# Moving the sum of squares of the W1/W2 expert weights from ScalarE to TensorE Gram matrices, with the schedule around it

A Trainium2 kernel in raw Bass, reviewed for correctness before it was run.

## The reference

~~~python
import numpy as np
import jax
import jax.numpy as jnp
def _softmax(x, axis=-1):
    return jax.nn.softmax(x, axis=axis)
def _gelu(x):
    return jax.nn.gelu(x, approximate=True)
def _silu(x):
    return jax.nn.silu(x)
def _sigmoid(x):
    return jax.nn.sigmoid(x)
def _layernorm(x, axis=-1, eps=1e-05):
    m = jnp.mean(x, axis=axis, keepdims=True)
    v = jnp.var(x, axis=axis, keepdims=True)
    return (x - m) / jnp.sqrt(v + eps)
def _scatter_add(tgt, idx, src, axis=0):
    return tgt.at[idx].add(src)
def _segment_sum(src, seg, n):
    return jax.ops.segment_sum(src, seg, n)
kernel_name = 'mk_xattn_ffn_d1_seqx_r4_f4103c'
def setup_inputs(seed: int=0):
    np.random.seed(seed)
    _w = jnp.asarray
    def _rec_inputs():
        import jax
        import jax.numpy as jnp
        _rk = jax.random.key(seed)
        x = -7.109e-05 + 0.9999 * jax.random.normal(jax.random.fold_in(_rk, 1), (4, 512, 512), jnp.float32)
        _lenS = 512 - jax.random.randint(jax.random.fold_in(_rk, 7), (4,), 0, max(1, 512 // 4) + 1, jnp.int32)
        _lenS2 = 512 - jax.random.randint(jax.random.fold_in(_rk, 8), (4,), 0, max(1, 512 // 4) + 1, jnp.int32)
        _ctx_512P = jax.random.normal(jax.random.fold_in(_rk, 11), (4, 16, 128), jnp.float32)
        _ctx_512c = jax.random.dirichlet(jax.random.fold_in(_rk, 511), 0.3 * jnp.ones((16,), jnp.float32), (4, 512))
        _ctx_512t = jnp.einsum('bsk,bkd->bsd', _ctx_512c, _ctx_512P)
        _ctx_512t = _ctx_512t * jax.lax.rsqrt(jnp.mean(jnp.square(_ctx_512t)) + 1e-12) * 0.953939
        ctx_512 = 2.81802e-05 + 1.00001 * (_ctx_512t + 0.3 * jax.random.normal(jax.random.fold_in(_rk, 611), (4, 512, 128), jnp.float32))
        return (x, ctx_512)
    x, ctx_512 = _rec_inputs()
    def _L0_xattn_setup():
        import jax, jax.numpy as jnp
        import numpy as np
        EPS = 1e-06
        IMAGE_DIMS = 512
        key = jax.random.key(seed)
        k1, k2, k3 = jax.random.split(key, 3)
        B, I, J, D = (16, 512, 512, 128)
        p = jax.random.normal(k1, (B, I, J), dtype=jnp.float32)
        k_v = jax.random.normal(k2, (B, J, D), dtype=jnp.float32)
        W_k = jax.random.normal(k3, (D, D), dtype=jnp.float32) * (1.0 / np.sqrt(D))
        b_k = jnp.zeros((D,), dtype=jnp.float32)
        ln_gamma = jnp.ones((J,), dtype=jnp.float32)
        ln_beta = jnp.zeros((J,), dtype=jnp.float32)
        return {'p': p, 'k_v': k_v, 'W_k': W_k, 'b_k': b_k, 'ln_gamma': ln_gamma, 'ln_beta': ln_beta}
    _L0_xattn_all = _L0_xattn_setup()
    _L0_xattn_in = {k: v for k, v in _L0_xattn_all.items() if k in ('W_k', 'b_k', 'ln_gamma', 'ln_beta')}
    del _L0_xattn_all
    def _L0_ffn_setup():
        import jax, jax.numpy as jnp
        import numpy as np
        TOP_K = 2
        key = jax.random.key(seed)
        ks = jax.random.split(key, 5)
        B, T, D, E, H = (4, 512, 512, 8, 352)
        s = 1.0 / np.sqrt(D)
        sh = 1.0 / np.sqrt(H)
        return {'x': jax.random.normal(ks[0], (B, T, D), dtype=jnp.float32), 'Wg': jax.random.normal(ks[1], (E, D), dtype=jnp.float32) * s, 'W1': jax.random.normal(ks[2], (E, H, D), dtype=jnp.float32) * s, 'W2': jax.random.normal(ks[3], (E, H, D), dtype=jnp.float32) * s, 'W3': jax.random.normal(ks[4], (E, D, H), dtype=jnp.float32) * sh}
    _L0_ffn_all = _L0_ffn_setup()
    _L0_ffn_in = {k: v for k, v in _L0_ffn_all.items() if k in ('Wg', 'W1', 'W2', 'W3')}
    del _L0_ffn_all
    return {'x': x, 'ctx_512': ctx_512, 'L0_xattn_W_k': _L0_xattn_in['W_k'], 'L0_xattn_b_k': _L0_xattn_in['b_k'], 'L0_xattn_ln_gamma': _L0_xattn_in['ln_gamma'], 'L0_xattn_ln_beta': _L0_xattn_in['ln_beta'], 'L0_ffn_Wg': _L0_ffn_in['Wg'], 'L0_ffn_W1': _L0_ffn_in['W1'], 'L0_ffn_W2': _L0_ffn_in['W2'], 'L0_ffn_W3': _L0_ffn_in['W3']}
def reference(x, ctx_512, L0_xattn_W_k, L0_xattn_b_k, L0_xattn_ln_gamma, L0_xattn_ln_beta, L0_ffn_Wg, L0_ffn_W1, L0_ffn_W2, L0_ffn_W3):
    import jax
    import jax.numpy as jnp
    def _L0_xattn_ref(p, k_v, W_k, b_k, ln_gamma, ln_beta):
        import jax, jax.numpy as jnp
        import numpy as np
        EPS = 1e-06
        IMAGE_DIMS = 512
        kv = k_v @ W_k.T + b_k
        out = jnp.einsum('bij,bjd->bid', p, kv)
        scale = IMAGE_DIMS ** (-0.5)
        sim = jnp.einsum('bid,bjd->bij', out, kv) * scale
        mu = jnp.mean(sim, axis=-1, keepdims=True)
        var = jnp.var(sim, axis=-1, keepdims=True)
        sim = (sim - mu) * jax.lax.rsqrt(var + EPS) * ln_gamma + ln_beta
        attn = jax.nn.softmax(sim, axis=-1)
        return attn
    def _L0_ffn_ref(x, Wg, W1, W2, W3):
        import jax, jax.numpy as jnp
        import numpy as np
        TOP_K = 2
        E = Wg.shape[0]
        scores = jnp.einsum('btd,ed->bte', x, Wg)
        topk_s, topk_i = jax.lax.top_k(scores, TOP_K)
        probs = jax.nn.softmax(topk_s, axis=-1)
        onehot = (topk_i[..., None] == jnp.arange(E)).astype(x.dtype)
        w = jnp.einsum('btk,btke->bte', probs, onehot)
        y = jnp.zeros_like(x)
        for e in range(E):
            h = jax.nn.silu(jnp.einsum('btd,hd->bth', x, W1[e])) * jnp.einsum('btd,hd->bth', x, W2[e])
            y = y + w[..., e:e + 1] * jnp.einsum('bth,dh->btd', h, W3[e])
        return y
    x = x + _L0_xattn_ref(_layernorm(x, axis=-1), ctx_512, L0_xattn_W_k, L0_xattn_b_k, L0_xattn_ln_gamma, L0_xattn_ln_beta)
    x = x + _L0_ffn_ref(_layernorm(x, axis=-1), L0_ffn_Wg, L0_ffn_W1, L0_ffn_W2, L0_ffn_W3)
    return x
_drawn_inputs = setup_inputs
def setup_inputs(seed=0):
    import zlib
    import numpy as np
    out = dict(_drawn_inputs(seed))
    spreads = {'L0_xattn_b_k': (0.0, 2.0),
     'L0_xattn_ln_gamma': (1.0, 0.6),
     'L0_xattn_ln_beta': (0.0, 2.0)}
    factors = {'ctx_512': 2.93, 'L0_xattn_W_k': 5.095}
    for name, (base, spread) in spreads.items():
        noise = np.random.default_rng([zlib.crc32(name.encode()), seed]).standard_normal(out[name].shape)
        drawn = base * np.exp(spread * noise) if base else spread * noise
        out[name] = jnp.asarray(drawn.astype(out[name].dtype))
    for name, factor in factors.items():
        out[name] = (out[name] * factor).astype(out[name].dtype)
    return out
~~~

## The kernel before

This version passed the check below.

Parts that the change does not touch are left out, as marked.

~~~python
from contextlib import ExitStack
import numpy as np
import concourse.bass as bass
from concourse import mybir
ALU = mybir.AluOpType
ACT = mybir.ActivationFunctionType
F32, F16, BF16, I32, U32 = mybir.dt.float32, mybir.dt.float16, mybir.dt.bfloat16, mybir.dt.int32, mybir.dt.uint32
AX = mybir.AxisListType
P = 128
B, N, D = 4, 512, 512
C = 128
E, H = 8, 352
T = B * N
TPB = N // P
G = T // P
DC = D // P
HCH = [(0, 128), (128, 128), (256, 96)]
HC = len(HCH)
TOPK = 2
NT = (TOPK * T + E * (P - 1)) // P
NQ = NT + 1
ROW = D + 4
XEPS, SEPS = 1e-5, 1e-6
NTHR = T // P
W12N, W3N = DC * 2 * H, HC * D
WH = W12N // 2
EARLY = 2
PLAIN = E
XAHEAD = 6
W3_ORDER = (4, 5, 6, 7, 0, 1, 2, 3)
W3_LOAD_SLOT = (8, 10, 11, 12, 13, 14, 15, 16)
W3_SQUARES = ((0,), (1,), (2,), (3,), (4,), (5, 6), (7,))
GROUPS = ((0, 4), (4, 4), (8, 4), (12, 3), (15, 1))
WARM_GATHER = 12
WARM_SLOT = 12
WARM_START = 48
NSCALE = 2.0 ** 10
WSCALE = 2.0 ** 15
def wait(eng, sem, value):
    if isinstance(value, int) and value <= 0:
        return
    eng.wait_ge(sem, value)
def build(nc, x, xT, ctxT, wkT, bk, gamma, beta, wgT, w12, w3, out):
    ctx = ExitStack()
    with ctx:
        def sb(name, shape, dt=F32):
            return ctx.enter_context(nc.sbuf_tensor(name, shape, dt))
        def sem(name):
            return ctx.enter_context(nc.semaphore(name))
        bank = [ctx.enter_context(nc.psum_tensor(f"bank{i}", [P, 512], F32)) for i in range(8)]
        n_table = nc.dram_tensor("n_table", [T, ROW], F32, kind="Internal").ap()
        Wp = sb("Wp", [P, (E + 1) * 2 * W12N], F16)
        W3 = sb("W3", [P, E * W3N])
        wst = [Wp[:, (e + 1) * 2 * W12N:(e + 2) * 2 * W12N].bitcast(F32) for e in range(E)]
        stage = sb("stage", [P, DC * N + T])
        w3p = [stage[:, o:o + W3N].bitcast(F16) for o in (0, DC * N)]
        xT_s = stage[:, 0:DC * N]
        ctx_s = stage[:, DC * N:DC * N + T]
        wjunk = Wp[:, 0:WH].bitcast(BF16)
        x_s = [W3[:, g * D:(g + 1) * D] if g < G - TPB else stage[:, DC * N + (g - G + TPB) * D:DC * N + (g - G + TPB + 1) * D]
               for g in range(G)]
        wk_s = sb("wk_s", [P, C])
        bk_s = sb("bk_s", [P, 1])
        wg_s = sb("wg_s", [P, DC, E])
        gam_s = sb("gam_s", [P, N])
        beta_s = sb("beta_s", [P, N])
        ng_s = sb("ng_s", [P, 3, ROW])
        kv_s = sb("kv_s", [P, N])
        kvg_s = sb("kvg_s", [P, N])
        kvj_s = sb("kvj_s", [P, TPB, C])
        G_s = sb("G_s", [P, C])
# ... lines 72 to 82 left out
        iota = sb("iota", [P, P])
        thr = sb("thr", [P, NTHR])
        tok1 = sb("tok1", [P, G])
        dump1 = sb("dump1", [P, 1])
        half = sb("half", [P, 1])
        inv_d = sb("inv_d", [P, 1])
        eps_x = sb("eps_x", [P, 1])
        spare_v = sb("spare_v", [1, 16])
        spare_a = sb("spare_a", [P, 2])
        spare_p = sb("spare_p", [1, 16])
        ones = sb("ones", [P, P])
        guard = sb("guard", [P, E])
        wsq = sb("wsq", [P, E, 2])
        wsum = sb("wsum", [P, E])
        wrs = sb("wrs", [P, E])
        wrec = sb("wrec", [P, E])
        wscale = sb("wscale", [P, E])
        winv = sb("winv", [P, E])
        winvh = sb("winvh", [P, E])
        w3sq = sb("w3sq", [P, E])
        w3sum = sb("w3sum", [P, E])
        w3rs = sb("w3rs", [P, E])
        w3sc = sb("w3sc", [P, E])
        w3rec = sb("w3rec", [P, E])
        yinv = sb("yinv", [P, E])
# ... lines 108 to 161 left out
        COLS = TPB * TOPK
# ... lines 163 to 174 left out
        wm = sb("wm", [P, 2])
        wsel = sb("wsel", [P, 2])
        wmul = sb("wmul", [P, 2])
        s_const = sem("s_const")
        s_key = sem("s_key")
        s_gam = sem("s_gam")
        s_cin = sem("s_cin")
        s_zst = sem("s_zst")
        s_xT = sem("s_xT")
        s_xl = [sem(f"s_xl{g}") for g in range(G)]
        s_w = [sem(f"s_wl{i}") for i in range(E)]
        s_w3 = [sem(f"s_w3_{i}") for i in range(E)]
        s_wq, s_wqp, s_wsum, s_wmax, s_wrs, s_wsc, s_wrec, s_winv = [
            sem(n) for n in ("s_wq", "s_wqp", "s_wsum", "s_wmax", "s_wrs", "s_wsc", "s_wrec", "s_winv")]
        s_hi, s_lo = sem("s_hi"), sem("s_lo")
        s_w3q, s_w3qp, s_w3s, s_w3r, s_w3sc, s_w3rec, s_yinv, s_yt = [
            sem(n) for n in ("s_w3q", "s_w3qp", "s_w3s", "s_w3r", "s_w3sc", "s_w3rec", "s_yinv", "s_yt")]
        s_w3h, s_w3l = sem("s_w3h"), sem("s_w3l")
        s_stn = [sem(f"s_stn{i}") for i in range(4)]
        s_wst = sem("s_wst")
        s_zr = sem("s_zr")
        s_ngam = sem("s_ngam")
        s_kvp, s_kv, s_kneg, s_kvc, s_kvjp, s_kvj = [sem(n) for n in ("s_kvp", "s_kv", "s_kneg", "s_kvc", "s_kvjp", "s_kvj")]
        s_Gp, s_G, s_op, s_o, s_ogp, s_prod, s_mp, s_msq, s_kvg = [
            sem(n) for n in ("s_Gp", "s_G", "s_op", "s_o", "s_ogp", "s_prod", "s_mp", "s_msq", "s_kvg")]
        s_dl, s_ed, s_wd, s_w1, s_w2, s_wi = [sem(n) for n in ("s_dl", "s_ed", "s_wd", "s_w1", "s_w2", "s_wi")]
# ... lines 201 to 214 left out
        NCONST = 20
# ... lines 216 to 296 left out
        def _(eng):
            eng.memset(ident[:, :], 0.0).then_inc(s_const, 1)
            eng.memset(below[:, :], 1.0).then_inc(s_const, 1)
            eng.memset(ones[:, :], 1.0).then_inc(s_const, 1)
            eng.memset(half[:, :], -0.5).then_inc(s_const, 1)
            eng.memset(inv_d[:, :], 1.0 / D).then_inc(s_const, 1)
            eng.memset(eps_x[:, :], XEPS).then_inc(s_const, 1)
            eng.memset(guard[:, :], 1e-30).then_inc(s_const, 1)
            eng.wait_ge(s_const, 7)
            eng.affine_select(out=ident[:, :], in_=ident[:, :], compare_op=ALU.not_equal, fill=1.0, base=0,
                              pattern=[[-1, P]], channel_multiplier=1).then_inc(s_const, 1)
            eng.affine_select(out=below[:, :], in_=below[:, :], compare_op=ALU.is_gt, fill=0.0, base=0,
                              pattern=[[1, P]], channel_multiplier=-1).then_inc(s_const, 1)
            eng.memset(ones16[:, :], 1.0).then_inc(s_const, 1)
            eng.memset(zero8[:, :], 0.0).then_inc(s_const, 1)
            for dst, step, n, first, mul in ((iota, 1, P, 0, 0), (thr, P, NTHR, 0, 0), (tok1, P, G, 1, 1), (dump1, 0, 1, T + 1, 1),
                                             (ecode, NTHR, E, 0, 0), (epart, 0, E, 0, 1)):
                eng.iota(dst[:, :], [[step, n]], base=first, channel_multiplier=mul,
                         allow_small_or_imprecise_dtypes=True).then_inc(s_const, 1)
            eng.memset(emask[:, :], 1.0).then_inc(s_const, 1)
            eng.wait_ge(s_const, 18)
# ... lines 318 to 322 left out
            def scale(b, i):
                g, k = g_of(b, i), i % 2
                eng.wait_ge(s_va, g + 1)
                wait(eng, s_T, g - 1)
                eng.tensor_tensor(alpha[:, k:k + 1], va[:, k:k + 1], half[:, :], ALU.pow).then_inc(s_al, 1)
            def norm(b, i):
                g, k = g_of(b, i), i % 2
                eng.wait_ge(s_sq, g + 1)
                eng.tensor_tensor(vd[:, k:k + 1], ssq[:, k:k + 1], inv_d[:, :], ALU.mult).then_inc(s_vd, 1)
                eng.wait_ge(s_vd, g + 1)
                eng.tensor_tensor(vr[:, k:k + 1], vd[:, k:k + 1], eps_x[:, :], ALU.add).then_inc(s_vr, 1)
                eng.wait_ge(s_vr, g + 1)
                wait(eng, s_n, g - 1)
                eng.tensor_tensor(rstd[:, k:k + 1], vr[:, k:k + 1], half[:, :], ALU.pow).then_inc(s_rs, 1)
                hold(eng, 0, (s_rs, g + 1), (s_stn[g % 4], 16 * (g // 4)), (s_nTp, g - 3))
                eng.tensor_scalar(n_t[g % 4], x_s[g], xneg[:, k:k + 1], rstd[:, k:k + 1], ALU.add, ALU.mult).then_inc(s_n, 1)
            def gamma_keys(b):
                eng.wait_ge(s_kvc, b + 1)
                wait(eng, s_ngam, 2)
                wait(eng, s_S, TPB * b)
                eng.tensor_tensor(kvg_s[:, :], kv_s[:, :], gam_s[:, :], ALU.mult).then_inc(s_kvg, 1)
            def slot(b, i):
                bn_, in_ = lead(b, i)
                if real(bn_):
                    scale(bn_, in_)
                n = TPB * (b + 1) + i - (TPB - 1)
                if n == 2 * E - 1:
                    eng.wait_ge(s_wmax, 1)
                    eng.tensor_tensor(wrs[:, :], wsum[:, :], half[:, 0:1].to_broadcast([P, E]), ALU.pow).then_inc(s_wrs, 1)
                b1, i1 = lag(b, i, 1)
                if real(b1):
                    norm(b1, i1)
                if i == 1 and real(b + 1):
                    gamma_keys(b + 1)
                if n == 17:
                    eng.wait_ge(s_mp, B)
                    eng.memset(zrow[:, :], 0.0).then_inc(s_zr, 1)
            gamma_keys(0)
            batches(slot)
            eng.wait_ge(s_idx, 1)
            for i in range(4):
                eng.wait_ge(s_stn[i], 16 * G // 4)
            eng.wait_ge(s_wst, 16 * B)
            eng.wait_ge(s_zst, 16)
            def gather(t):
# ... lines 368 to 379 left out
            for t in range(NT):
                gather(t + 3)
                if t == PLAIN - 2:
                    eng.wait_ge(s_w3s, 1)
                    eng.tensor_tensor(w3rs[:, :], w3sum[:, :], half[:, 0:1].to_broadcast([P, E]), ALU.pow).then_inc(s_w3r, 1)
                eng.wait_ge(s_y, t + 1)
                wait(eng, s_sct, 16 * t)
                eng.indirect_dma_start(out=out, out_offset=bass.IndirectOffsetOnAxis(ap=sidx[:, t:t + 1], axis=0),
                                       in_=ym[t % 2], in_offset=None, compute_op=ALU.add).then_inc(s_sct, 16)
        @block.scalar
        def _(eng):
            eng.wait_ge(s_const, 4)
            eng.activation(spare_a[:, 0:1], half[:, :], ACT.Exp)
            def kv_evac(b):
                eng.wait_ge(s_kvp, b + 1)
                wait(eng, s_kvg, b)
                wait(eng, s_kneg, b)
                eng.activation(kv_s[:, :], bank[0][:, :], ACT.Identity, bias=bk_s[:, 0:1], accum_out=ksum[:, 0:1]).then_inc(s_kv, 1)
            def kvj_evac(b):
                eng.wait_ge(s_kvjp, b + 1)
# ... lines 400 to 403 left out
                wait(eng, s_S, TPB * b)
                wait(eng, s_prod, b)
                eng.activation(oT_s[:, :], bank[1][:, :], ACT.Copy).then_inc(s_o, 1)
            def scaled(b, i):
                g, k = g_of(b, i), i % 2
                eng.wait_ge(s_S, g + 1)
                eng.wait_ge(s_al, g + 1)
                wait(eng, s_x1, g - 1)
                eng.activation(L_s[:, k, :], bank[2 + g % 3][:, :], ACT.Copy, scale=alpha[:, k:k + 1]).then_inc(s_T, 1)
            def slot(b, i):
                n = TPB * (b + 1) + i - (TPB - 1)
                weight_loads(n)
                weights(n)
                b3, i3 = lag(b, i, 3)
                if real(b3):
                    g = g_of(b3, i3)
                    eng.wait_ge(s_nTp, g + 1)
                    eng.wait_ge(s_scp, g + 1)
                    eng.activation(nT_s[:, i3 % 2, :], bank[6][:, :], ACT.Copy).then_inc(s_nT, 1)
                if i == 0 and real(b - 2):
                    router_exp(b - 2)
                if real(b):
                    g, k = g_of(b, i), i % 2
                    eng.wait_ge(s_L, g + 1)
                    wait(eng, s_ei, g - 1)
                    eng.activation(L_s[:, k, :], L_s[:, k, :], ACT.Exp, scale=-1.0, bias=lmin[:, k:k + 1],
                                   accum_out=esum[:, k:k + 1]).then_inc(s_E, 1)
                bn_, in_ = lead(b, i)
                if real(bn_):
# ... lines 433 to 436 left out
                if real(b1):
# ... lines 438 to 441 left out
                    eng.activation(junk[:, :], x_s[g], ACT.Square, bias=xneg[:, k:k + 1],
                                   accum_out=ssq[:, k:k + 1]).then_inc(s_sq, 1)
                if i == 3 and real(b + 2):
                    kv_evac(b + 2)
                if i == 0 and real(b + 1):
                    kvj_evac(b + 1)
                if n == 18:
                    w12_high(0, 0)
                    w12_high(0, 1)
            def w3_square(k):
                e = W3_ORDER[k]
                eng.wait_ge(s_w3[e], 16)
                wait(eng, s_w3q, k)
                eng.activation(w3junk, W3[:, e * W3N:(e + 1) * W3N], ACT.Square, accum_out=w3sq[:, e:e + 1]).then_inc(s_w3q, 1)
            def router_exp(b):
                eng.wait_ge(s_dl, b + 1)
                cols = bass.ds(b * TPB, TPB)
                eng.activation(edl[:, cols], dlt[:, cols], ACT.Exp).then_inc(s_ed, 1)
            def squares(k, h):
                eng.wait_ge(s_w[k], 16)
                wait(eng, s_wq, 2 * k + h)
                eng.activation(wjunk, wst[k][:, h * WH:(h + 1) * WH], ACT.Square,
                               accum_out=wsq[:, k, h:h + 1]).then_inc(s_wq, 1)
            def w12_high(k, h):
                if k >= E:
                    return
                eng.wait_ge(s_wsc, 1)
                wait(eng, s_lo, 2 * k - 1)
                eng.activation(Wp[:, 2 * k * W12N + h * WH:2 * k * W12N + (h + 1) * WH], wst[k][:, h * WH:(h + 1) * WH],
                               ACT.Copy, scale=wscale[:, k:k + 1]).then_inc(s_hi, 1)
            def weight_loads(n):
                if n == 0 or (n % 2 == 1 and 3 + n // 2 < E):
                    e = 2 if n == 0 else 3 + n // 2
                    eng.dma_start(wst[e], w12[e]).then_inc(s_w[e], 16)
                if n in W3_LOAD_SLOT:
                    e = W3_ORDER[W3_LOAD_SLOT.index(n)]
                    if e < TPB:
                        for g in range(e * W3N // D, (e + 1) * W3N // D):
                            eng.wait_ge(s_xl[g], 32)
                        eng.wait_ge(s_n, (e + 1) * W3N // D)
                    eng.dma_start(W3[:, e * W3N:(e + 1) * W3N], w3[e]).then_inc(s_w3[e], 16)
            def weights(n):
                if n // 2 + 1 < E:
                    squares(n // 2 + 1, n % 2)
            eng.wait_ge(s_key, 16 * 3)
            kv_evac(0)
            kvj_evac(0)
            o_evac(0)
            squares(0, 0)
            squares(0, 1)
            batches(slot)
            router_exp(B - 1)
            def mT_evac(t):
                if t < NT:
                    eng.wait_ge(s_mTp, t + 1)
                    wait(eng, s_bp, t - 1)
                    eng.activation(nTm[t % 2][:, 0:D], bank[5][:, :], ACT.Copy, scale=NSCALE).then_inc(s_mT, 1)
            def w3_high(t, e, c):
                if PLAIN <= t < NT:
                    wait(eng, s_yp, t - 1)
                    eng.activation(w3p[t % 2][:, c * D:(c + 1) * D], W3[:, bass.ds(e * W3N + c * D, D)], ACT.Copy,
                                   scale=w3sc[:, bass.ds(e, 1)]).then_inc(s_w3h, 1)
# ... lines 504 to 532 left out
            eng.wait_ge(s_et, 1)
            eng.wait_ge(s_tab, len(GROUPS))
            eng.wait_ge(s_winv, 2)
            for g in range(G - TPB, G):
                eng.wait_ge(s_xl[g], 32)
# ... lines 538 to 545 left out
        def _(eng):
            def centre_keys(b):
                eng.wait_ge(s_kv, b + 1)
                eng.tensor_scalar(kneg[:, :], ksum[:, :], -1.0 / N, None, ALU.mult).then_inc(s_kneg, 1)
                eng.wait_ge(s_kneg, b + 1)
                eng.tensor_scalar(kv_s[:, :], kv_s[:, :], kneg[:, 0:1], None, ALU.add).then_inc(s_kvc, 1)
# ... lines 552 to 575 left out
            def classes(q):
# ... lines 577 to 581 left out
                eng.tensor_tensor(oh[:, g0:g0 + m, :, :], wrow[:, g0:g0 + m, 2:4, None].to_broadcast([P, m, TOPK, E]),
                                  iota[:, None, None, 0:E].to_broadcast([P, m, TOPK, E]), ALU.is_equal).then_inc(s_oh, 1)
            def class_sums(q):
                g0, m = GROUPS[q]
                eng.wait_ge(s_oh, q + 1)
                with nc.allow_low_precision(reason="whole numbers up to 32"):
                    eng.tensor_reduce(csum[:, q, :], oh[:, 0:g0 + m, :, :].rearrange("p g k e -> p e (g k)"), AX.X, ALU.add).then_inc(s_cs, 1)
            def router(b):
                cols = bass.ds(b * TPB, TPB)
# ... lines 591 to 593 left out
            def places(q):
# ... lines 595 to 598 left out
                eng.tensor_tensor(pick[:, 0:m * TOPK, :].rearrange("p (g k) e -> p g k e", k=TOPK), oh[:, g0:g0 + m, :, :],
                                  bank[0][:, 0:m * E].rearrange("p (g e) -> p g e", e=E)[:, :, None, :].to_broadcast([P, m, TOPK, E]),
                                  ALU.mult).then_inc(s_pick, 1)
                eng.wait_ge(s_pick, q + 1)
                with nc.allow_low_precision(reason="whole numbers up to 16384"):
                    eng.tensor_reduce(posi[:, cols], pick[:, 0:m * TOPK, :], AX.X, ALU.add).then_inc(s_pos, 1)
                eng.wait_ge(s_pos, q + 1)
                eng.tensor_scalar(ri[:, cols], posi[:, cols], P - 1, None, ALU.bitwise_and).then_inc(s_rq, 1)
# ... lines 607 to 611 left out
            def columns(q):
# ... lines 613 to 617 left out
                eng.wait_ge(s_rqf, 2 * q + 1)
                eng.tensor_tensor(oh_r[:, a, :, ring], steps8[:, :, ring], rf[:, None, cols].to_broadcast(shape), ALU.is_equal).then_inc(s_ohp, 1)
                eng.wait_ge(s_rqf, 2 * q + 2)
                eng.tensor_tensor(oh_c[:, a, :, ring], steps8[:, :, ring], qf[:, None, cols].to_broadcast(shape), ALU.is_equal).then_inc(s_ohc, 1)
                eng.wait_ge(s_ohp, q + 1)
                eng.tensor_tensor(oh_r[:, a, :, ring], oh_r[:, a, :, ring],
                                  tok16[:, g0:g0 + m, :].rearrange("p g k -> p (g k)")[:, None, :].to_broadcast(shape), ALU.mult).then_inc(s_ohr, 1)
            def router_weights(b):
                cols = bass.ds(b * TPB, TPB)
                eng.wait_ge(s_ed, b + 1)
                eng.tensor_scalar(wden[:, cols], edl[:, cols], 1.0, None, ALU.add).then_inc(s_wd, 1)
                eng.wait_ge(s_wd, b + 1)
                w1 = wrow[:, cols, 0:1].rearrange("p g a -> p (g a)")
                w2 = wrow[:, cols, 1:2].rearrange("p g a -> p (g a)")
                eng.reciprocal(w1, wden[:, cols]).then_inc(s_w1, 1)
                eng.wait_ge(s_w1, b + 1)
                eng.tensor_tensor(w2, edl[:, cols], w1, ALU.mult).then_inc(s_w2, 1)
            def weight_sums():
                eng.wait_ge(s_wqp, 1)
                eng.tensor_reduce(wsum[:, :], bank[7][:, E:3 * E].rearrange("p (e h) -> p e h", h=2), AX.X, ALU.add).then_inc(s_wsum, 1)
                eng.wait_ge(s_wsum, 1)
                eng.tensor_tensor(wsum[:, :], wsum[:, :], guard[:, :], ALU.max).then_inc(s_wmax, 1)
            def weight_scale():
                eng.wait_ge(s_wrs, 1)
                eng.tensor_scalar(wscale[:, :], wrs[:, :], WSCALE, None, ALU.mult).then_inc(s_wsc, 1)
                eng.tensor_scalar(winvh[:, :], wrs[:, :], 2.0 ** 7 / (WSCALE * NSCALE), None, ALU.mult).then_inc(s_winv, 1)
                eng.reciprocal(wrec[:, :], wrs[:, :]).then_inc(s_wrec, 1)
                eng.wait_ge(s_wrec, 1)
                eng.tensor_scalar(winv[:, :], wrec[:, :], 1.0 / (WSCALE * NSCALE), None, ALU.mult).then_inc(s_winv, 1)
            def w12_low(k, h):
                if k >= E:
                    return
                eng.wait_ge(s_hi, 2 * k + h + 1)
                wait(eng, s_lo, 2 * k)
# ... lines 652 to 654 left out
                eng.scalar_tensor_tensor(low[:, cols], wst[k][:, cols], wscale[:, k:k + 1], high[:, cols],
                                         ALU.mult, ALU.subtract).then_inc(s_lo, 1)
            def slot(b, i):
                if i == 3 and real(b + 1):
                    square_in(b + 1)
                bn_, in_ = lead(b, i)
                if real(bn_):
                    x_stats(bn_, in_)
                    if i < TPB - 1:
                        scale_in(bn_, in_)
                if real(b):
                    g, k = g_of(b, i), i % 2
                    hold(eng, 4, (s_T, g + 1), (s_E, g - 1))
                    eng.tensor_tensor_reduce(L_s[:, k, :], L_s[:, k, :], beta_s[:, :], 1.0, 3.0e38, ALU.add, ALU.min,
                                             lmin[:, k:k + 1]).then_inc(s_L, 1)
                b1, i1 = lag(b, i, 1)
                if real(b1):
                    g, k = g_of(b1, i1), i1 % 2
                    eng.wait_ge(s_E, g + 1)
                    eng.reciprocal(einv[:, k:k + 1], esum[:, k:k + 1]).then_inc(s_ei, 1)
                    eng.wait_ge(s_ei, g + 1)
                    wait(eng, s_sq, g - 1)
                    wait(eng, s_n, g - 1)
                    eng.scalar_tensor_tensor(x_s[g], L_s[:, k, :], einv[:, k:k + 1], x_s[g], ALU.mult, ALU.add,
                                             accum_out=xsum[:, k:k + 1]).then_inc(s_x1, 1)
                    eng.wait_ge(s_x1, g + 1)
                    eng.tensor_scalar(xneg[:, k:k + 1], xsum[:, k:k + 1], -1.0 / D, None, ALU.mult).then_inc(s_xn, 1)
                if i == TPB - 1 and real(bn_):
                    mean_square(bn_)
                    scale_in(bn_, in_)
                if i == 2 and real(b + 1):
                    gram_copy(b + 1)
                n = TPB * (b + 1) + i - (TPB - 1)
                if n == 2 * E:
                    weight_scale()
                if i == 0 and real(b - 2):
                    router_weights(b - 2)
                if i == 3 and real(b + 2):
                    centre_keys(b + 2)
                if n == 20:
                    places(3)
                    columns(3)
                b3, i3 = lag(b, i, 4)
                if real(b3):
                    g = g_of(b3, i3)
                    eng.wait_ge(s_scp, g + 3)
                    eng.wait_ge(s_ti, g + 1)
                    eng.tensor_copy(sc[:, :], score_bank(g)[:, 0:E]).then_inc(s_sc, 1)
                    hold(eng, 5, (s_sc, g + 2))
                    eng.max(top[:, i3, :], sc[:, :]).then_inc(s_top, 1)
                    hold(eng, 6, (s_top, g + 1))
                    eng.max_index(topi[:, i3, :], top[:, i3, :], sc[:, :]).then_inc(s_ti, 1)
                    for q, (g0, m) in enumerate(GROUPS):
                        if g == g0 + m - 1:
                            classes(q)
                            if q + 1 < len(GROUPS):
                                class_sums(q)
                    if i3 == 3:
                        router(b3)
                if n == 2 * E - 2:
                    weight_sums()
                if i == 0 and 1 < b < B:
                    places(b - 2)
                if n == 18:
                    places(2)
                if n in (11, 14, 18):
                    columns((n - 11) // 3 if n < 18 else 2)
            eng.memset(spare_v[:, 12:13], 0.0).then_inc(s_scp, 1)
            eng.memset(spare_v[:, 13:14], 0.0).then_inc(s_scp, 1)
            eng.memset(spare_v[:, 14:15], 0.0).then_inc(s_sc, 1)
            eng.memset(spare_v[:, 15:16], 0.0).then_inc(s_ti, 1)
            eng.wait_ge(s_const, NCONST)
            eng.tensor_copy(steps8[:, :, :], iota[:, :, None].to_broadcast([P, P, TPB * TOPK])).then_inc(s_eoff, 1)
            eng.tensor_copy(tok16[:, :, :], tok1[:, :, None].to_broadcast([P, G, TOPK])).then_inc(s_eoff, 1)
            eng.tensor_copy(eoff[:, :, :], ecode[:, None, :].to_broadcast([P, TPB, E])).then_inc(s_eoff, 1)
            eng.tensor_tensor(espread[:, :], epart[:, :], ecode[:, :], ALU.subtract).then_inc(s_esp, 1)
            eng.wait_ge(s_esp, 1)
            eng.tensor_tensor_reduce(espread[:, :], espread[:, :], emask[:, :], 1.0, 0.0, ALU.mult, ALU.add, jcol[:, :]).then_inc(s_jcol, 1)
            centre_keys(0)
            eng.wait_ge(s_gam, 16 * 2)
            eng.tensor_scalar(gam_s[:, :], gam_s[:, :], -1.0, None, ALU.mult).then_inc(s_ngam, 1)
            eng.tensor_scalar(beta_s[:, :], beta_s[:, :], -1.0, None, ALU.mult).then_inc(s_ngam, 1)
            gram_copy(0)
            batches(slot)
# ... lines 739 to 756 left out
            eng.tensor_scalar(sel[:, :], iota[:, 0:NQ], jcol[:, 0:1], qstart[:, 0:1], ALU.subtract, ALU.is_equal).then_inc(s_sel, 1)
            eng.wait_ge(s_tab, len(GROUPS))
            eng.tensor_copy(tabT[:, :], bank[5][:, 0:P]).then_inc(s_tabT, 1)
            eng.wait_ge(s_gp, 1)
            eng.tensor_scalar(gidx[:, :], bank[6][:, 0:NQ], -1.0, 0.0, ALU.add, ALU.max).then_inc(s_idx, 1)
            then(eng.tensor_scalar(tfree[:, 0:NQ], bank[6][:, 0:NQ], 0.0, dump1[:, 0:1], ALU.is_equal, ALU.mult))
            eng.scalar_tensor_tensor(sidx[:, :], bank[6][:, 0:NQ], -1.0, tfree[:, 0:NQ], ALU.add, ALU.add).then_inc(s_idx, 1)
            then(eng.tensor_tensor(cmp_t, iota[:, 0:NQ, None].to_broadcast([P, NQ, E]),
                                   tend[:, None, :].to_broadcast([P, NQ, E]), ALU.is_ge))
# ... lines 766 to 768 left out
            def w3_sums():
                eng.wait_ge(s_hTp, PLAIN - 1)
                eng.tensor_tensor(w3sum[:, :], bank[6][:, HC * P:HC * P + E], guard[:, :], ALU.max).then_inc(s_w3s, 1)
            def raw_scale():
                eng.wait_ge(s_winv, 2)
                eng.scalar_tensor_tensor(yraw[:, :], winv[:, :], 2.0 ** 43, winv[:, :], ALU.mult, ALU.mult).then_inc(s_yraw, 1)
            def w3_scale():
# ... lines 776 to 837 left out
        def _(eng):
# ... lines 839 to 872 left out
            def table(q):
# ... lines 874 to 880 left out
                tabled.append(q)
                mm.then_inc(s_tab, 1)
            def keys(b):
                wait(eng, s_prod, b)
                eng.matmul(bank[0][:, :], wk_s[:, :], ctx_s[:, bass.ds(b * N, N)], start=True, stop=True).then_inc(s_kvp, 1)
            def turn_keys(b):
                eng.wait_ge(s_kvc, b + 1)
                wait(eng, s_msq, b)
                for c in range(TPB):
                    mm = eng.transpose(bank[1][:, c * C:(c + 1) * C], kv_s[:, c * P:(c + 1) * P], ident[:, :])
                mm.then_inc(s_kvjp, 1)
            def gram(b):
                if b == B - 1:
# ... lines 894 to 896 left out
                for c in range(TPB):
                    mm = eng.matmul(bank[0][:, 0:C], kvj_s[:, c, :], kvj_s[:, c, :], start=(c == 0), stop=(c == TPB - 1))
                mm.then_inc(s_Gp, 1)
            def outs(b):
                eng.wait_ge(s_xT, 16 * (b + 1))
                eng.wait_ge(s_kvj, b + 1)
                for c in range(DC):
                    mm = eng.matmul(bank[1][:, :], kvj_s[:, c, :], xT_s[:, c * N:(c + 1) * N], start=(c == 0), stop=(c == DC - 1))
                mm.then_inc(s_op, 1)
            def gram_outs(b):
                eng.wait_ge(s_G, b + 1)
                eng.wait_ge(s_o, b + 1)
                eng.matmul(bank[0][:, :], G_s[:, :], oT_s[:, :], start=True, stop=True).then_inc(s_ogp, 1)
            def squares(b):
                eng.wait_ge(s_prod, b + 1)
                for i in range(TPB):
                    mm = eng.matmul(bank[1][:, i:i + 1], prod_s[:, i * P:(i + 1) * P], ones[:, 0:1], start=True, stop=True)
                mm.then_inc(s_mp, 1)
            def sims(b, i):
                g = g_of(b, i)
                eng.wait_ge(s_o, b + 1)
                eng.wait_ge(s_kvg, b + 1)
                wait(eng, s_T, g - 2)
                eng.matmul(bank[2 + g % 3][:, :], oT_s[:, i * P:(i + 1) * P], kvg_s[:, :], start=True, stop=True).then_inc(s_S, 1)
            def turn_n(b, i):
                if real(b):
                    g, k = g_of(b, i), i % 2
                    eng.wait_ge(s_n, g + 1)
                    wait(eng, s_nT, g)
                    for c in range(DC):
                        mm = eng.transpose(bank[6][:, c * P:(c + 1) * P], n_t[g % 4][:, c * P:(c + 1) * P], ident[:, :])
                    mm.then_inc(s_nTp, 1)
            def weight_norms(n):
                wait(eng, s_sc, n - 4)
                eng.wait_ge(s_wq, 2 * E)
                eng.matmul(bank[7][:, E:3 * E], ones[:, :], wsq[:, :, :].rearrange("p e h -> p (e h)"), start=True, stop=True).then_inc(s_wqp, 1)
            def router(b, i):
                g = g_of(b, i)
                eng.wait_ge(s_nT, g + 1)
                if score_bank(g) is bank[7]:
                    eng.wait_ge(s_sc, g + 1)
                else:
                    eng.wait_ge(s_T, G)
                for c in range(DC):
                    mm = eng.matmul(score_bank(g)[:, 0:E], nT_s[:, i % 2, c * P:(c + 1) * P], wg_s[:, c, :], start=(c == 0), stop=(c == DC - 1))
                mm.then_inc(s_scp, 1)
            def drain(n):
                if n == 17:
# ... lines 945 to 956 left out
                    table(2)
                    rank(4)
                    counts()
                    table(3)
                    table(4)
            def slot(b, i):
                n = TPB * (b + 1) + i - (TPB - 1)
                if b >= B:
                    drain(n)
                    return
                if i == 3 and real(b + 1):
                    squares(b + 1)
                if n == 2 * E - 2:
                    weight_norms(n)
                if n == 2 * E - 1:
                    eng.wait_ge(s_wsum, 1)
                b3, i3 = lag(b, i, 4)
                if real(b3):
                    router(b3, i3)
                if i == 0 and b > 1:
                    rank(b - 2)
                ba, ia = lead(b, i, 2)
                if real(ba) and i != 2:
                    sims(ba, ia)
                if i == 3 and real(b + 2):
                    keys(b + 2)
                if i == 0 and real(b + 1):
                    turn_keys(b + 1)
                warm(ones16[:, :], WARM_SLOT)
                turn_n(*lag(b, i, 2))
                if i == 1 and real(b + 1):
                    gram(b + 1)
                    outs(b + 1)
                if i == 2 and real(b + 1):
                    gram_outs(b + 1)
                    sims(ba, ia)
                if n == 13:
                    table(0)
            eng.wait_ge(s_const, NCONST)
            warm(ones16[:, :], WARM_START)
            eng.wait_ge(s_key, 16 * 3)
            keys(0)
            warm(ones16[:, :], 2 * WARM_SLOT)
            turn_keys(0)
            warm(ones16[:, :], WARM_SLOT)
            gram(0)
            outs(0)
            gram_outs(0)
            sims(0, 0)
# ... lines 1006 to 1008 left out
            eng.wait_ge(s_tabT, 1)
            eng.matmul(bank[6][:, 0:NQ], tabT[:, :], sel[:, :], start=True, stop=True).then_inc(s_gp, 1)
            warm(oh[:, :, :, :].rearrange("p g k e -> p (g k e)"), WARM_GATHER, 7)
            def turn_rows(t):
                if t < NT:
                    eng.wait_ge(s_ng[t % 3], 16 * (t // 3 + 1))
                    wait(eng, s_ml, t)
                    for c in range(DC):
                        mm = eng.transpose(bank[5][:, c * P:(c + 1) * P], ng[t % 3][:, c * P:(c + 1) * P], ident[:, :])
                    mm.then_inc(s_mTp, 1)
            def up(e, which, r):
                for c in range(DC):
# ... lines 1021 to 1083 left out
def kernel(x, ctx_512, L0_xattn_W_k, L0_xattn_b_k, L0_xattn_ln_gamma, L0_xattn_ln_beta, L0_ffn_Wg, L0_ffn_W1, L0_ffn_W2, L0_ffn_W3):
# ... lines 1085 to 1105 left out
    aps = [nc.dram_tensor(f"in_{k}", v.shape, F32, kind="ExternalInput").ap() for k, v in arrays.items()]
    out = nc.dram_tensor("out_0", [T + P, D], F32, kind="ExternalOutput").ap()
# ... lines 1108 to 1111 left out
~~~

## The change

The power-of-norm scale for each expert's W1/W2 block needs a sum of squares, which cost ScalarE sixteen Square passes. The new version reads the upper 16 bits of each fp32 weight as bf16 and accumulates `w^T w` over 22 chunks in `bank[5][:, P:2 * P]`. VectorE then takes the diagonal with one multiply-and-add against `ident`. The Gram matmuls replace the warm-up matmuls in the early slots, and the norm, power and scale steps and the first table each move one slot later.

~~~diff
--- before.py
+++ after.py
@@ -32,8 +32,9 @@
 W3_SQUARES = ((0,), (1,), (2,), (3,), (4,), (5, 6), (7,))
 GROUPS = ((0, 4), (4, 4), (8, 4), (12, 3), (15, 1))
 WARM_GATHER = 12
 WARM_SLOT = 12
+GRAM_SLOTS = ((0,), (1,), (2, 3), (4, 5), (6, 7), (8, 9), (10, 11), (12, 13))
 WARM_START = 48
 NSCALE = 2.0 ** 10
 WSCALE = 2.0 ** 15
 def wait(eng, sem, value):
@@ -55,9 +56,9 @@
         stage = sb("stage", [P, DC * N + T])
         w3p = [stage[:, o:o + W3N].bitcast(F16) for o in (0, DC * N)]
         xT_s = stage[:, 0:DC * N]
         ctx_s = stage[:, DC * N:DC * N + T]
-        wjunk = Wp[:, 0:WH].bitcast(BF16)
+        upper = [Wp[:, (e + 1) * 2 * W12N:(e + 2) * 2 * W12N].bitcast(BF16).rearrange("p (n t) -> p n t", t=2)[:, :, 1] for e in range(E)]
         x_s = [W3[:, g * D:(g + 1) * D] if g < G - TPB else stage[:, DC * N + (g - G + TPB) * D:DC * N + (g - G + TPB + 1) * D]
                for g in range(G)]
         wk_s = sb("wk_s", [P, C])
         bk_s = sb("bk_s", [P, 1])
@@ -91,9 +92,10 @@
         spare_a = sb("spare_a", [P, 2])
         spare_p = sb("spare_p", [1, 16])
         ones = sb("ones", [P, P])
         guard = sb("guard", [P, E])
-        wsq = sb("wsq", [P, E, 2])
+        wsq = sb("wsq", [P, E])
+        diag = sb("diag", [P, P])
         wsum = sb("wsum", [P, E])
         wrs = sb("wrs", [P, E])
         wrec = sb("wrec", [P, E])
         wscale = sb("wscale", [P, E])
@@ -183,10 +185,10 @@
         s_xT = sem("s_xT")
         s_xl = [sem(f"s_xl{g}") for g in range(G)]
         s_w = [sem(f"s_wl{i}") for i in range(E)]
         s_w3 = [sem(f"s_w3_{i}") for i in range(E)]
-        s_wq, s_wqp, s_wsum, s_wmax, s_wrs, s_wsc, s_wrec, s_winv = [
-            sem(n) for n in ("s_wq", "s_wqp", "s_wsum", "s_wmax", "s_wrs", "s_wsc", "s_wrec", "s_winv")]
+        s_wg, s_wq, s_wqp, s_wmax, s_wrs, s_wsc, s_wrec, s_winv = [
+            sem(n) for n in ("s_wg", "s_wq", "s_wqp", "s_wmax", "s_wrs", "s_wsc", "s_wrec", "s_winv")]
         s_hi, s_lo = sem("s_hi"), sem("s_lo")
         s_w3q, s_w3qp, s_w3s, s_w3r, s_w3sc, s_w3rec, s_yinv, s_yt = [
             sem(n) for n in ("s_w3q", "s_w3qp", "s_w3s", "s_w3r", "s_w3sc", "s_w3rec", "s_yinv", "s_yt")]
         s_w3h, s_w3l = sem("s_w3h"), sem("s_w3l")
@@ -345,14 +347,14 @@
                 bn_, in_ = lead(b, i)
                 if real(bn_):
                     scale(bn_, in_)
                 n = TPB * (b + 1) + i - (TPB - 1)
-                if n == 2 * E - 1:
-                    eng.wait_ge(s_wmax, 1)
-                    eng.tensor_tensor(wrs[:, :], wsum[:, :], half[:, 0:1].to_broadcast([P, E]), ALU.pow).then_inc(s_wrs, 1)
                 b1, i1 = lag(b, i, 1)
                 if real(b1):
                     norm(b1, i1)
+                if n == 2 * E:
+                    eng.wait_ge(s_wmax, 1)
+                    eng.tensor_tensor(wrs[:, :], wsum[:, :], half[:, 0:1].to_broadcast([P, E]), ALU.pow).then_inc(s_wrs, 1)
                 if i == 1 and real(b + 1):
                     gamma_keys(b + 1)
                 if n == 17:
                     eng.wait_ge(s_mp, B)
@@ -412,9 +414,8 @@
                 eng.activation(L_s[:, k, :], bank[2 + g % 3][:, :], ACT.Copy, scale=alpha[:, k:k + 1]).then_inc(s_T, 1)
             def slot(b, i):
                 n = TPB * (b + 1) + i - (TPB - 1)
                 weight_loads(n)
-                weights(n)
                 b3, i3 = lag(b, i, 3)
                 if real(b3):
                     g = g_of(b3, i3)
                     eng.wait_ge(s_nTp, g + 1)
@@ -456,13 +457,8 @@
             def router_exp(b):
                 eng.wait_ge(s_dl, b + 1)
                 cols = bass.ds(b * TPB, TPB)
                 eng.activation(edl[:, cols], dlt[:, cols], ACT.Exp).then_inc(s_ed, 1)
-            def squares(k, h):
-                eng.wait_ge(s_w[k], 16)
-                wait(eng, s_wq, 2 * k + h)
-                eng.activation(wjunk, wst[k][:, h * WH:(h + 1) * WH], ACT.Square,
-                               accum_out=wsq[:, k, h:h + 1]).then_inc(s_wq, 1)
             def w12_high(k, h):
                 if k >= E:
                     return
                 eng.wait_ge(s_wsc, 1)
@@ -479,17 +475,12 @@
                         for g in range(e * W3N // D, (e + 1) * W3N // D):
                             eng.wait_ge(s_xl[g], 32)
                         eng.wait_ge(s_n, (e + 1) * W3N // D)
                     eng.dma_start(W3[:, e * W3N:(e + 1) * W3N], w3[e]).then_inc(s_w3[e], 16)
-            def weights(n):
-                if n // 2 + 1 < E:
-                    squares(n // 2 + 1, n % 2)
             eng.wait_ge(s_key, 16 * 3)
             kv_evac(0)
             kvj_evac(0)
             o_evac(0)
-            squares(0, 0)
-            squares(0, 1)
             batches(slot)
             router_exp(B - 1)
             def mT_evac(t):
                 if t < NT:
@@ -633,11 +624,13 @@
                 eng.wait_ge(s_w1, b + 1)
                 eng.tensor_tensor(w2, edl[:, cols], w1, ALU.mult).then_inc(s_w2, 1)
             def weight_sums():
                 eng.wait_ge(s_wqp, 1)
-                eng.tensor_reduce(wsum[:, :], bank[7][:, E:3 * E].rearrange("p (e h) -> p e h", h=2), AX.X, ALU.add).then_inc(s_wsum, 1)
-                eng.wait_ge(s_wsum, 1)
-                eng.tensor_tensor(wsum[:, :], wsum[:, :], guard[:, :], ALU.max).then_inc(s_wmax, 1)
+                eng.tensor_tensor(wsum[:, :], bank[7][:, E:2 * E], guard[:, :], ALU.max).then_inc(s_wmax, 1)
+            def diagonal(k):
+                eng.wait_ge(s_wg, k + 1)
+                eng.tensor_tensor_reduce(diag[:, :], bank[5][:, P:2 * P], ident[:, :], 1.0, 0.0, ALU.mult, ALU.add,
+                                         wsq[:, k:k + 1]).then_inc(s_wq, 1)
             def weight_scale():
                 eng.wait_ge(s_wrs, 1)
                 eng.tensor_scalar(wscale[:, :], wrs[:, :], WSCALE, None, ALU.mult).then_inc(s_wsc, 1)
                 eng.tensor_scalar(winvh[:, :], wrs[:, :], 2.0 ** 7 / (WSCALE * NSCALE), None, ALU.mult).then_inc(s_winv, 1)
@@ -666,8 +659,12 @@
                     g, k = g_of(b, i), i % 2
                     hold(eng, 4, (s_T, g + 1), (s_E, g - 1))
                     eng.tensor_tensor_reduce(L_s[:, k, :], L_s[:, k, :], beta_s[:, :], 1.0, 3.0e38, ALU.add, ALU.min,
                                              lmin[:, k:k + 1]).then_inc(s_L, 1)
+                n = TPB * (b + 1) + i - (TPB - 1)
+                for k in range(E):
+                    if n == GRAM_SLOTS[k][-1] + 1:
+                        diagonal(k)
                 b1, i1 = lag(b, i, 1)
                 if real(b1):
                     g, k = g_of(b1, i1), i1 % 2
                     eng.wait_ge(s_E, g + 1)
@@ -683,10 +680,9 @@
                     mean_square(bn_)
                     scale_in(bn_, in_)
                 if i == 2 and real(b + 1):
                     gram_copy(b + 1)
-                n = TPB * (b + 1) + i - (TPB - 1)
-                if n == 2 * E:
+                if n == 2 * E + 1:
                     weight_scale()
                 if i == 0 and real(b - 2):
                     router_weights(b - 2)
                 if i == 3 and real(b + 2):
@@ -710,9 +706,9 @@
                             if q + 1 < len(GROUPS):
                                 class_sums(q)
                     if i3 == 3:
                         router(b3)
-                if n == 2 * E - 2:
+                if n == 2 * E - 1:
                     weight_sums()
                 if i == 0 and 1 < b < B:
                     places(b - 2)
                 if n == 18:
@@ -927,10 +923,18 @@
                         mm = eng.transpose(bank[6][:, c * P:(c + 1) * P], n_t[g % 4][:, c * P:(c + 1) * P], ident[:, :])
                     mm.then_inc(s_nTp, 1)
             def weight_norms(n):
                 wait(eng, s_sc, n - 4)
-                eng.wait_ge(s_wq, 2 * E)
-                eng.matmul(bank[7][:, E:3 * E], ones[:, :], wsq[:, :, :].rearrange("p e h -> p (e h)"), start=True, stop=True).then_inc(s_wqp, 1)
+                eng.wait_ge(s_wq, E)
+                eng.matmul(bank[7][:, E:2 * E], ones[:, :], wsq[:, :], start=True, stop=True).then_inc(s_wqp, 1)
+            def weight_gram(k, first, last):
+                eng.wait_ge(s_w[k], 16)
+                wait(eng, s_wq, k)
+                for c in range(first, last):
+                    w_ = upper[k][:, c * P:(c + 1) * P]
+                    mm = eng.matmul(bank[5][:, P:2 * P], w_, w_, start=(c == 0), stop=(c == W12N // P - 1))
+                if last == W12N // P:
+                    mm.then_inc(s_wg, 1)
             def router(b, i):
                 g = g_of(b, i)
                 eng.wait_ge(s_nT, g + 1)
                 if score_bank(g) is bank[7]:
@@ -965,12 +969,12 @@
                     drain(n)
                     return
                 if i == 3 and real(b + 1):
                     squares(b + 1)
-                if n == 2 * E - 2:
+                if n == 2 * E - 1:
                     weight_norms(n)
-                if n == 2 * E - 1:
-                    eng.wait_ge(s_wsum, 1)
+                if n == 2 * E:
+                    eng.wait_ge(s_wmax, 1)
                 b3, i3 = lag(b, i, 4)
                 if real(b3):
                     router(b3, i3)
                 if i == 0 and b > 1:
@@ -981,17 +985,22 @@
                 if i == 3 and real(b + 2):
                     keys(b + 2)
                 if i == 0 and real(b + 1):
                     turn_keys(b + 1)
-                warm(ones16[:, :], WARM_SLOT)
+                if n > GRAM_SLOTS[E - 1][-1] + 1:
+                    warm(ones16[:, :], WARM_SLOT)
+                for k, slots in enumerate(GRAM_SLOTS):
+                    if n in slots:
+                        h, part = slots.index(n), W12N // P // len(slots)
+                        weight_gram(k, h * part, (h + 1) * part)
                 turn_n(*lag(b, i, 2))
                 if i == 1 and real(b + 1):
                     gram(b + 1)
                     outs(b + 1)
                 if i == 2 and real(b + 1):
                     gram_outs(b + 1)
                     sims(ba, ia)
-                if n == 13:
+                if n == 14:
                     table(0)
             eng.wait_ge(s_const, NCONST)
             warm(ones16[:, :], WARM_START)
             eng.wait_ge(s_key, 16 * 3)
~~~

## The check

The check is the build for the chip, then a run in the instruction-level simulator with its race detector on. The run must end, and the outputs must be finite and agree with the reference within bounds. The ways it can end:

A. it passes
B. a data race: two accesses to the same memory (SBUF, PSUM or DRAM) that nothing orders, a PSUM bank conflict among them
C. a semaphore race: a wait that different increments can meet, or an increment or clear that is not ordered with a wait and can change what the wait sees
D. deadlock or hang: instructions wait on each other for ever, whether the build finds the cycle, the simulator stops, or the run times out
E. NaN or inf turns up in an output or on the way
F. wrong values: finite, but they differ from the reference by more than the check allows
G. a read of memory that was never written or still holds another tile's data, or an access out of bounds
H. the build refuses the kernel: no space, an operand or instruction that the hardware rules do not allow, or a check of the builder such as low-precision accumulation
I. the chip stops the program with an error

## The review, before the run

`n = TPB * (b + 1) + i - (TPB - 1)` gives slot n=1 for (0,0), so a slot's own row group is g=n-1. Lag 2 is n-3 and lag 4 is n-5.

**Gram arithmetic.** W12N = 2816, so there are 22 chunks, split 22 or 11+11 by `GRAM_SLOTS`. Start is at c==0 only, and `s_wg` is raised after c==21. Index 1 of each 16-bit pair is the fp32 high half. Truncation slightly enlarges the scale, but `wscale` and `winv` both come from `wrs`, so it cancels. Scaled weights stay near 2^15 at most, below the fp16 limit. Safe.

**Counts.** `s_wg` and `s_wq` each reach 8. Gram k waits `s_wq >= k` and diagonal k waits `s_wg >= k+1`. This also orders the rewrites of `diag` transitively. Safe.

**Weight buffers.** PE waits `s_w[k]`. ScalarE's `w12_high` no longer follows its own `s_w` wait. It is still ordered by s_wg, s_wq, s_wqp, s_wmax, s_wrs and s_wsc, which also protects `wst[k-1]` from being overwritten while PE reads it. Safe.

**Deadlock.** Diagonal k sits in the VectorE slot after the Gram's last slot, behind the `s_T` hold. That hold needs sims from two slots back. PE in slot 4 needs diagonal(2) from VectorE slot 4, which needs only PE slot 3. Weight 2 is issued in ScalarE slot 0 and weight 7 in slot 9, both before use. The late chain is PE norms 15, VectorE sums 15, Pool power 16, VectorE scale 17, ScalarE high 18. No cycle found.

**Bank 7.** At n=15 `wait(eng, s_sc, n - 4)` is 11, the copy of g=9 counting the seeded increment. Router 10 follows, and VectorE reads `bank[7][:, E:2 * E]` after its copy of g=10. PE slot 16 waits `s_wmax` before router 11. Ordered by bank.

**Bank 5, the doubtful place.** Between Grams, the `s_wq` wait protects the diagonal's read. Warm-up returns at n=15, behind `weight_norms` and its `eng.wait_ge(s_wq, E)`. Its default bank is not shown.

The first table moved to `if n == 14: table(0)`. The table is read as `bank[5][:, 0:P]`, so table(0) writes bank 5. VectorE also runs diagonal(7) in slot 14, reading `bank[5][:, P:2 * P]`.

In slot 14 the visible PE waits are these:
- Router 9 waits `s_nT` 10 and, if its bank is 7, `s_sc` 10 (copy of g=8, VectorE slot 13).
- Sims 15 waits `s_T` 13.
- turn_n for g=11 waits `s_n` 12 and `s_nT` 11.

`s_n` 12 comes from Pool norm(11), which reaches back to VectorE slot 13 through `xneg`. None of these reaches VectorE slot 14. The input of table(0) is columns(0), produced at n=11, so its wait should already be met. The wait on `s_wq` 8 comes only in PE slot 15.

Nothing visible therefore orders the PE write of bank 5 against VectorE's read. The columns are disjoint, but the Trainium skill's "PSUM — Partial Sum Buffer" says a TensorE write and a VectorE read in one bank and quadrant at once collide even at different columns. The code guards bank 7 this way with waits that matter only at bank level.

Timing does not settle it. After `xneg` for g=11, VectorE still has router work, places(1), x_stats, the row minimum and diagonal(7). PE needs one Square, Pool's norm and four transposes. The two can land together. Table(0) at n=15, or a wait on `s_wq` 8 before it, would close this.

**Build.** `diag` adds 512 bytes per partition, the semaphore count is unchanged, and the strided bf16 operands look legal. Hidden uses of `wjunk` or `s_wsum` are unlikely.

**Least trust:** table(0) in slot 14 against diagonal(7). The doubt left is a wait inside the unseen body of `table`, or a check that ignores disjoint columns.

A 36%, B 51%, C 2%, D 4%, E 1%, F 2%, G 1%, H 3%, I 0%.
Forecast: B.

## The result

The version failed with a data race.

~~~text
PsumBankConflict: PSUM bank conflict (core 0): PE WRITE(bank5) and the earlier DVE READ(bank5) both use PSUM bank 5, partitions 0-31, and nothing orders them: the earlier instruction is DVE instruction #212 and engine PE is only synchronized with DVE instructions through #198. Two engines may not access one 2048-byte PSUM bank within the same 32-partition quadrant at the same time, reads included and whether or not their bytes overlap (here partitions 0-127 on DVE and 0-127 on PE): the bank is one single-ported RAM per partition and the hardware does not arbitrate. On trn2 the NEFF runs to completion and NRT reports TRAINIUM_NC_ERROR_TYPE_PSUM_COLLISION (NRT_EXEC_COMPLETED_WITH_ERR, code 1004), a colliding read can return corrupted data and a colliding Activation or DVE write is mostly dropped; measured for every pairing of a PE write, an Activation read or write and a DVE read or write in one block, clean across quadrants and across banks. Order the two with a semaphore wait, or put them on different banks. (neuron-cc's scheduler fences such pairs, in a pass concourse does not run; Tile serializes the accesses to each PSUM bank.)
Prior Instruction I-3477 : DVE TENSOR_TENSOR_REDUCE wait:S[s_wg]>=8 out=[dt.float32@diag_set:[[128, 128], [1, 128]], dt.float32@wsq_set+7:[[8, 128], [1, 1]]] in=[dt.float32@bank5_set+128:[[512, 128], [1, 128]], dt.float32@ident_set:[[128, 128], [1, 128]], 0, 1] isa_opcode=174 verify=True op_name=TENSOR_TENSOR_REDUCE rd1_en=True subdim=0 shape=CustomDveShape.TTSS imm2=0.0 row=1 perf_max=0 stateful=False 
Current Instruction I-6315 :  PE Matmult wait:S[s_ohr]>=1 out=[dt.float32@bank5_set:[[512, 128], [1, 128]]] in=[dt.float16@stage_set:[[8192, 128], [8, 128]], dt.float16@stage_set+2048:[[8192, 128], [8, 128]]] start_tensor_calc=True stop_tensor_calc=False tile_size=(128, 128) tile_position=(0, 0) 
~~~

## The repair

A later version passed the same check. Against the failing version:

~~~diff
--- before.py
+++ after.py
@@ -994,18 +994,19 @@
                         weight_gram(k, h * part, (h + 1) * part)
                 turn_n(*lag(b, i, 2))
                 if i == 1 and real(b + 1):
                     gram(b + 1)
                     outs(b + 1)
                 if i == 2 and real(b + 1):
                     gram_outs(b + 1)
                     sims(ba, ia)
                 if n == 14:
+                    eng.wait_ge(s_wq, E)
                     table(0)
             eng.wait_ge(s_const, NCONST)
             warm(ones16[:, :], WARM_START)
             eng.wait_ge(s_key, 16 * 3)
             keys(0)
             warm(ones16[:, :], 2 * WARM_SLOT)
             turn_keys(0)
             warm(ones16[:, :], WARM_SLOT)
             gram(0)
~~~

## Why

**The two accesses.** The reader is `diagonal(7)` on VectorE. It waits `eng.wait_ge(s_wg, k + 1)` with k=7, which is the `wait:S[s_wg]>=8` in the message. It reads `bank[5][:, P:2 * P]`.

The writer is the first matmul of `table(0)` on TensorE. The message shows its wait, `S[s_ohr]>=1`, and its output at the start of bank 5. Later code reads that table as `bank[5][:, 0:P]`. The columns are disjoint, 0-127 against 128-255, but the bank and the four quadrants are the same.

**Where they stand.** `GRAM_SLOTS[7]` is `(12, 13)`, so `if n == GRAM_SLOTS[k][-1] + 1` puts `diagonal(7)` in VectorE slot 14. `if n == 14: table(0)` is in TensorE slot 14. TensorE program order places the table after the last Gram matmul. It says nothing about VectorE's read of the Gram result.

**What TensorE has waited for by then.**
- `s_ohr` 1 comes from `columns(0)`, issued at VectorE n=11.
- The last Gram waited `wait(eng, s_wq, k)` with k=7. That covers `diagonal(0)` to `diagonal(6)`, the last of them in VectorE slot 12.
- `turn_n` in slot 14 handles g=11 and waits `s_n` 12. Through Pool's norm this reaches `xneg` for g=11, in VectorE slot 13.
- `router` in slot 14 handles g=9. If its bank is 7, it waits `s_sc` 10. One increment is seeded, so this is the copy of g=8, also in VectorE slot 13.
- `sims` for g=15 waits `s_T` 13, which leads back to VectorE slot 12.

All of these precede VectorE slot 14. The message agrees: TensorE is synchronized with VectorE only through #198, and the read is #212. The wait that would cover it, `eng.wait_ge(s_wq, E)` in `weight_norms`, comes in TensorE slot 15, one slot too late.

**Why the old version passed.** It had no `diagonal`, and none of its printed code reads bank 5 on VectorE during the slots. The change gave bank 5 another use, with a VectorE read, and moved the table from 13 to 14. That clears the last Gram slot but not the reader of its result.

**The repair.** One line, `eng.wait_ge(s_wq, E)` directly before `table(0)`. Only `diagonal` increments `s_wq`, once for each k, so the value 8 means that `diagonal(7)` has completed. TensorE writes in program order after that, so the conflict is removed, not hidden. No other line changed.

The line adds no cycle. VectorE's path to `diagonal(7)` needs `s_wg` 8 from TensorE slot 13, and `s_T` 14, which rests on `sims` for g=13 from TensorE slot 12. Nothing from `table(0)` onward is needed, and the repaired version passed. The later tables stand after this wait in TensorE order, so it covers them too.

**Not settled.** The body of `table` is not printed; only its wait on `s_ohr` appears in the message. Which instruction is #198 is not shown. No run shows that the two accesses overlap in time, only that nothing orders them. Placing `table(0)` after `weight_norms` in slot 15 would also put it behind `s_wq` 8 (not run).

## On a chip

Yes, whenever the two overlap in time: the Trainium skill's "PSUM — Partial Sum Buffer" says a TensorE write and a VectorE read in one bank and quadrant collide even at disjoint columns, the hardware does not arbitrate, the read can return wrong data and the run ends with status 1004, though near the edge of the overlap the data can be wrong without the error. By the code, the corrupted values would be expert 7's column of `wsq`, from which its sum of squares is formed. Whether the overlap occurs with this kernel's timing is not shown.

## The review in hindsight

The review forecast B and named the exact pair, `table(0)` against `diagonal(7)` in slot 14. The deciding step was listing the main TensorE waits in that slot (it left out the `s_o` and `s_kvg` waits of `sims`, which earlier slots already met) and asking how far into VectorE they reach: "None of these reaches VectorE slot 14." It then set beside that the `s_wq` 8 wait, which TensorE meets only in slot 15. It also applied the bank-level rule and did not stop at the columns being disjoint. The repair is one of the two it proposed.

One small flaw lies in the timing paragraph. "After `xneg` for g=11, VectorE still has router work" counts from `xneg`, yet the review's own `s_sc` 10 wait can reach the copy of g=8. In VectorE's `slot` that copy comes after `xneg`, so the unordered stretch may be shorter than described. This does not affect the conclusion.

## What to carry to other kernels

When a PSUM bank gets a second tenant, order every access of one tenant against every access of the other from a different engine, reads included, by bank and quadrant, even where the columns do not overlap. Program order on TensorE places one matmul after another, but it does not place a matmul after another engine's read of the earlier result. When a write is moved to a later slot to make room, find the wait that covers the last reader and check that it stands before the write, not a slot behind it.
